# A change to a kernel

A Trainium2 kernel in Tile. Each change is traced through the code before it is run; then its result is given, and at the end why.

## The inputs

The reference program's inputs, by name, type and shape:

~~~text
x: float32 [32, 512, 128]
adj: float32 [32, 512, 512]
L0_gnn_W: float32 [128, 128]
L0_gnn_b: float32 [128]
L1_gnn_W_in: float32 [128, 128]
L1_gnn_b_in: float32 [128]
L1_gnn_W_out: float32 [128, 128]
L1_gnn_b_out: float32 [128]
L1_gnn_W_node: float32 [128, 128]
L1_gnn_b_node: float32 [128]
L1_gnn_W_upd: float32 [128, 384]
L1_gnn_b_upd: float32 [128]
L2_gnn_ws0: float32 [128, 128]
L2_gnn_bs0: float32 [128]
L2_gnn_wd0: float32 [128, 128]
L2_gnn_bd0: float32 [128]
L2_gnn_wn0: float32 [128, 128]
L2_gnn_bn0: float32 [128]
L2_gnn_wu0: float32 [384, 128]
L2_gnn_bu0: float32 [128]
L2_gnn_ws1: float32 [128, 128]
L2_gnn_bs1: float32 [128]
L2_gnn_wd1: float32 [128, 128]
L2_gnn_bd1: float32 [128]
L2_gnn_wn1: float32 [128, 128]
L2_gnn_bn1: float32 [128]
L2_gnn_wu1: float32 [384, 128]
L2_gnn_bu1: float32 [128]
L2_gnn_ws2: float32 [256, 128]
L2_gnn_bs2: float32 [128]
L2_gnn_wd2: float32 [256, 128]
L2_gnn_bd2: float32 [128]
L2_gnn_wn2: float32 [256, 128]
L2_gnn_bn2: float32 [128]
L2_gnn_wu2: float32 [384, 128]
L2_gnn_bu2: float32 [128]
L2_gnn_ws3: float32 [384, 128]
L2_gnn_bs3: float32 [128]
L2_gnn_wd3: float32 [384, 128]
L2_gnn_bd3: float32 [128]
L2_gnn_wn3: float32 [384, 128]
L2_gnn_bn3: float32 [128]
L2_gnn_wu3: float32 [384, 128]
L2_gnn_bu3: float32 [128]
L3_gnn_W_msg: float32 [128, 128]
L3_gnn_b_msg: float32 [128]
L3_gnn_W_ih: float32 [384, 128]
L3_gnn_b_ih: float32 [384]
L3_gnn_W_hh: float32 [384, 128]
L3_gnn_b_hh: float32 [384]
~~~

## The kernel

This version passes the check below. Parts that the changes do not touch are left out, as marked.

~~~python
import heapq
from contextlib import ExitStack
import numpy as np
import concourse.bacc as bacc
import concourse.bass as bass
import concourse.tile as tile
from concourse import mybir
from concourse._compat import with_exitstack
from concourse.bass_utils import run_bass_kernel_spmd
from concourse.masks import make_identity
F32 = mybir.dt.float32
AF = mybir.ActivationFunctionType
ALU = mybir.AluOpType
AX = mybir.AxisListType
P = 128
B, N, D = 32, 512, 128
NC = N // P
# ... lines 18 to 34 stand in the diff
W_L1_UPD = W_L1_NODE + D
W_L2 = []
_at = W_L1_UPD + 3 * D
for _k in L2_CHUNKS:
    W_L2.append((_at, _at + _k * 2 * D))
    _at += _k * 3 * D
W_L3_MSG = _at
W_L3_IH = W_L3_MSG + D
W_L3_HH = W_L3_IH + 3 * D
W_COLS = W_L3_HH + 3 * D
RAW_L2 = []
_at = 0
for _k in L2_CHUNKS:
    RAW_L2.append((_at, _at + _k * 3 * D))
    _at += (_k + 1) * 3 * D
# ... lines 50 to 58 stand in the diff
        self.uses = []
        self.left = 0
        self.slot = self.old = self.tile = None
    def ap(self):
        if self.tile is None:
            pool = self.plan.psum if self.kind == "bank" else self.plan.sb
            self.tile = pool.tile(list(self.shape), F32, name=self.name, tag=f"{self.kind}_{self.slot}", bufs=1)
        return self.tile
class Op:
    __slots__ = ("engine", "us", "land", "emit", "after", "next", "waits", "bufs", "batch", "rank", "later", "tail", "ready", "key", "yields", "opens", "closes")
class Plan:
# ... lines 70 to 74 left out
        self.sb, self.psum, self.places, self.kept = sb, psum, places, kept
        self.ops, self.tags = [], {}
        self.batch = 0
    def buf(self, kind, shape=(P, N), name=None):
        if kind in self.places:
            return Buf(self, f"{name or kind}_{self.batch}", kind, shape)
        made = self.tags.setdefault(kind, [])
        b = Buf(self, f"{kind}_{self.batch}", kind, shape)
        ring = RING.get(kind, SMALL)
        b.slot, b.old = len(made) % ring, made[-ring] if len(made) >= ring else None
        made.append(b)
        return b
    def bank(self, name):
        return self.buf("bank", name=f"ps_{name}")
    def op(self, engine, us, emit, reads=(), writes=(), kb=0.0, rank=None, later=0.0, yields=False, behind=()):
        o = Op()
        o.engine, o.us, o.land, o.emit, o.batch, o.rank, o.later = engine, us, 0.0, emit, self.batch, rank, later
        o.yields, o.opens, o.closes = yields, 0, 0
        if kb:
            o.us = max(self.ISSUE, kb / self.RATE)
            o.land = self.TRANSFER + kb / self.ALONE - o.us
        o.after, o.next, o.bufs = dict.fromkeys(behind, True), [], []
        for group, written in ((reads, False), (writes, True)):
            for item in group:
                buf, part = item if isinstance(item, tuple) else (item, None)
                if written and buf.old is not None:
                    for other, _, _ in buf.old.uses:
                        o.after[other] = True
                for other, p, w in buf.uses:
                    if (w or written) and other is not o and (part is None or p is None or part & p):
                        o.after[other] = True
                buf.uses.append((o, part, written))
                if buf not in o.bufs:
                    o.bufs.append(buf)
        self.ops.append(o)
        return o
    def way(self, first, last):
        first.opens += 1
        last.closes += 1
# ... lines 114 to 136 left out
        def event(at, what, o=None):
# ... lines 138 to 194 left out
    WARM, COLD, RISE, SHORT = 0.2225, 0.428, 3.5, 0.7
    def kept_warm(self, done, product, begin):
        banks = {x for o in done for x in o.bufs if x.kind == "bank"}
        out, at, cold = [], begin, self.RISE
        for o in done:
            if o.engine == "PE":
# ... lines 201 to 208 left out
                at = o.ready + o.us
# ... lines 210 to 216 left out
def gnn_stack(
# ... lines 218 to 223 left out
    raw: bass.AP,
    bcol: bass.AP,
    brow: bass.AP,
    out: bass.AP,
):
    nc = tc.nc
    const = ctx.enter_context(tc.tile_pool(name="const", bufs=1))
# ... lines 231 to 237 stand in the diff
    rf_sb = const.tile([P, len(ROW_OF) * 2 * D], F32, name="rf_sb")
    b1_sb = const.tile([P, 2], F32, name="b1_sb")
    cf_sb = const.tile([P, len(L2_CHUNKS)], F32, name="cf_sb")
    t_sb = const.tile([P, T_COLS], F32, name="t_sb")
    cg_sb = const.tile([P, 4], F32, name="cg_sb")
    ident = const.tile([P, P], F32, name="ident")
    neg_half = const.tile([P, 2 * NC], F32, name="neg_half")
    def wt(col, n=D):
        return w_sb[:, col:col + n]
# ... lines 247 to 253 stand in the diff
        return 0.07 + n / 1920
    def t_act(n, pointers=0):
        return 0.09 + 0.093 * pointers + n / 1150
    def t_pool(n):
        return 0.15 + n / 450
    def t_pow(n):
        return 0.45 + 0.157 * n
    def op(*args, **kwargs):
        return plan.op(*args, **kwargs)
    def first(name):
        return FIRST.index(name) if name in FIRST else None
    def const_buf(name, ap):
        b = Buf(plan, name, name, None)
        b.tile, b.slot = ap, 0
        return b
    W1, W2F, W3, CS, RS, RF, CF, TS, ID, NH, CG, B1 = (const_buf(n, t) for n, t in (
        ("w1", w_sb), ("w2", w_sb), ("w3", w_sb), ("c_sb", c_sb), ("r_sb", r_sb), ("rf_sb", rf_sb),
        ("cf_sb", cf_sb), ("t_sb", t_sb), ("ident", ident), ("neg_half", neg_half), ("cg_sb", cg_sb), ("b1_sb", b1_sb)))
# ... lines 272 to 281 stand in the diff
        return W_L2[i][1] + n * D if k == 2 else W_L2[i][0] + (2 * n + k) * D
    def t15(k):
        return t_sb[:, FIFTEEN + k * D:FIFTEEN + (k + 1) * D]
    def setup():
# ... lines 286 to 294 stand in the diff
        op("SP", 0.5, lambda: nc.sync.dma_start(c_sb, bcol), [], [CS], kb=9, rank=first("c"))
# ... lines 296 to 305 stand in the diff
        raws = []
        for i in (0, 2, 3):
            lo, hi = RAW_L2[i][0], RAW_L2[i + 1][0] if i == 2 else RAW_COLS if i == 3 else RAW_L2[2][0]
            buf = plan.buf("s8", (P, NC, N), f"raw{i}")
            op("SP", 0.5, lambda buf=buf, lo=lo, hi=hi: nc.sync.dma_start(
                buf.ap().rearrange("p c n -> p (c n)")[:, :hi - lo], raw[:, lo:hi]), [], [buf], kb=(hi - lo) / 2, rank=first(f"raw{i}"))
            raws += [(buf, lo)] * (2 if i == 0 else 1)
        op("SP", 0.5, lambda: nc.sync.dma_start(w_sb[:, W_L3_MSG:], w[:, first_l2:]), [], [W3], kb=(W_COLS - W_L3_MSG) / 2)
        def block(i, col):
            buf, lo = raws[i]
            return buf.ap().rearrange("p c n -> p (c n)")[:, col - lo:col - lo + D]
        for i, (k, (proj, upd)) in enumerate(zip(L2_CHUNKS, RAW_L2, strict=True)):
            part = [0, 2] * k + [1] * k
            buf = raws[i][0]
            for lo in range(0, 3 * k, NC):
# ... lines 321 to 326 left out
                at = W_L2[i][0] + lo * D
# ... lines 328 to 331 left out
            for j in range(2):
# ... lines 333 to 336 left out
                mm(ps, lambda t, j=j: t[:, j * D:(j + 1) * D],
                   lambda c=c0 + j: c_sb[:, c:c + 1].to_broadcast([P, P]),
                   lambda i=i, c=upd + 2 * j * D: block(i, c), D, True, True, [buf, CS])
            mm(ps, lambda t: t[:, 2 * D:2 * D + 1], lambda i=i, c=upd + D: block(i, c),
               lambda c=c0 + 2: c_sb[:, c:c + 1], 1, True, True, [buf, CS])
            op("DVE", 0.08, lambda ps=ps, i=i, c=c0 + 3: nc.vector.tensor_add(
                cf_sb[:, i:i + 1], ps.ap()[:, 2 * D:2 * D + 1], c_sb[:, c:c + 1]), [ps, CS], [(CF, {i})])
            if i == 1:
                op("DVE", 0.08, lambda ps=ps: nc.vector.tensor_copy(b1_sb, ps.ap()[:, :2]), [ps], [B1])
# ... lines 346 to 353 stand in the diff
                return t_sb[:, at + k * D:at + (k + 1) * D]
            combine(0, lambda o, p=b12, q=b11: nc.vector.tensor_sub(o, wt(p), wt(q)), [wbuf])
# ... lines 356 to 362 stand in the diff
            def part(z):
                return (TS, {FIFTEEN + z}) if isinstance(z, int) else (W2F, {LAYER_OF[z[1]]})
            def emit():
                if how == "neg":
                    nc.vector.scalar_tensor_tensor(at(dst), at(x), -1.0, at(y), op0=ALU.mult, op1=ALU.subtract)
                else:
                    nc.vector.tensor_tensor(at(dst), at(x), at(y), op=ALU.add if how == "add" else ALU.subtract)
# ... lines 370 to 382 left out
        weigh((2, 1), (2, 1), (0, 1), "add")
        weigh((1, 2), (1, 2), (0, 2), "add")
        weigh((1, 2), (1, 2), (1, 1), "add")
    def program(b):
        plan.batch = b
        def buf(tag, shape=(P, N), name=None):
            return plan.buf(tag, shape, name)
# ... lines 390 to 395 stand in the diff
            xo = buf("s2", rows_shape, "xo")
            id_half = buf("s2", (P, NC, P), "id_half")
            for k, by in enumerate((0.5, -0.5)):
                op("DVE", t_ts(P), lambda k=k, by=by: nc.vector.tensor_scalar_mul(id_half.ap()[:, k, :], ident, by), [ID], [(id_half, {k})])
            ps = plan.bank("gate")
            mm(ps, lambda t: t, lambda: wt(W_L3_HH + 2 * D), lambda: h3T.ap(), N, True, True, [h3T, W3])
            op("ACT", t_act(N, 1), lambda ps=ps: nc.scalar.activation(hn.ap(), ps.ap(), AF.Identity, bias=cg_sb[:, 2:3], scale=0.5), [ps, CG], [hn])
            for k in range(2):
                s, part = slice(k * H, (k + 1) * H), {k}
# ... lines 405 to 409 left out
            for k in range(2):
                s, part = slice(k * H, (k + 1) * H), {k}
                ps_r, ps_n, ps_z, *ps_o = (plan.bank("gate") for _ in range(5))
                def gate(ps, lo, col, m, start, stop, mpart=None, s=s):
                    mm(ps, lambda t: t[:, lo:lo + H], lambda: wt(col), lambda: m.ap()[:, s], H, start, stop,
                       [(m, mpart) if mpart else m, W3], later=3.0 * k)
                def act(dst, src, fn, cg=None, reads=(), part=part, s=s, **kw):
                    bias = {} if cg is None else {"bias": cg_sb[:, cg:cg + 1]}
# ... lines 418 to 425 left out
                op("DVE", t_tt(H), lambda s=s: nc.vector.scalar_tensor_tensor(
                    u.ap()[:, s], rp.ap()[:, s], 1.0, hn.ap()[:, s], op0=ALU.add, op1=ALU.mult), [(rp, part), hn], [(u, part)])
                op("DVE", t_tt(H), lambda s=s, ps_n=ps_n: nc.vector.tensor_add(u.ap()[:, s], u.ap()[:, s], ps_n.ap()[:, :H]),
                   [(u, part), ps_n], [(u, part)])
                act(zp, lambda ps_z=ps_z: ps_z.ap()[:, :H], AF.Tanh, 1, [ps_z], scale=0.5)
                act(n, lambda s=s: u.ap()[:, s], AF.Tanh, 3, [(u, part)])
                op("DVE", t_tt(H), lambda s=s: nc.vector.scalar_tensor_tensor(
                    q.ap()[:, s], zp.ap()[:, s], 1.0, h3T.ap()[:, s], op0=ALU.add, op1=ALU.mult), [(zp, part), h3T], [(q, part)])
                op("DVE", t_tt(H), lambda s=s: nc.vector.scalar_tensor_tensor(
                    nw.ap()[:, s], zp.ap()[:, s], -1.0, n.ap()[:, s], op0=ALU.add, op1=ALU.mult), [(zp, part), (n, part)], [(nw, part)])
# ... lines 436 to 440 left out
                    op("DVE", t_tt(D), lambda c=2 * k + j, ps=ps_o[j]: nc.vector.tensor_add(
                        xo.ap()[:, c, :], x3.ap()[:, c, :], ps.ap()[:, :D]), [x3, ps_o[j]], [(xo, {2 * k + j})])
                op("SP", 0.4, lambda k=k: nc.sync.dma_start(out[b][:, 2 * k:2 * k + 2, :], xo.ap()[:, 2 * k:2 * k + 2, :]),
                   [(xo, {2 * k, 2 * k + 1})], [], kb=H / 2)
        xt, a, aT = buf("s2", rows_shape, "x"), buf("s8", (P, NC, N), "a"), buf("s8", (P, NC, N), "aT")
        sums = buf("sums", (P, 2 * NC))
        pieces = NC if b == 0 else 2
        def load(dst, src, kb, rank, behind=()):
# ... lines 449 to 464 left out
            op("DVE", 0.08, lambda: nc.vector.tensor_scalar_add(v8.ap()[:, 0:NC], mv.ap()[:, :, 1], LN_EPS), [mv], [(v8, {0})])
            return mv
        def normed_by_chunk(xin, out_tag):
            v8, inv, nb = buf("v8", (P, 2 * NC)), buf("sc", (P, 3 * NC)), buf("nb", (P, NC))
            mv = moments(xin, v8)
            op("POOL", t_pow(NC), lambda: nc.gpsimd.tensor_tensor(inv.ap()[:, :NC], v8.ap()[:, :NC], neg_half[:, :NC], op=ALU.pow),
               [(v8, {0}), NH], [(inv, {0})])
            h, stat = buf("s2", rows_shape, out_tag), sums
            for c in range(NC):
                at, mark = NC + c, 1 + c
                op("DVE", t_tt(N), lambda c=c: nc.vector.tensor_reduce(stat.ap()[:, c:c + 1], a.ap()[:, c, :], AX.X, ALU.add),
                   [(a, {c})], [(stat, {c})])
                op("DVE", 0.08, lambda c=c, at=at: nc.vector.tensor_scalar_add(v8.ap()[:, at:at + 1], stat.ap()[:, c:c + 1], 1.0),
                   [(stat, {c})], [(v8, {mark})])
                op("POOL", t_pow(1), lambda at=at: nc.gpsimd.tensor_tensor(
                    inv.ap()[:, at:at + 1], v8.ap()[:, at:at + 1], neg_half[:, :1], op=ALU.pow), [(v8, {mark}), NH], [(inv, {mark})])
                op("DVE", 0.08, lambda c=c: nc.vector.tensor_mul(
                    inv.ap()[:, 2 * NC + c:2 * NC + c + 1], inv.ap()[:, c:c + 1], inv.ap()[:, NC + c:NC + c + 1]),
                   [(inv, {0, mark})], [(inv, {mark + NC})])
                op("DVE", 0.08, lambda c=c: nc.vector.scalar_tensor_tensor(
                    nb.ap()[:, c:c + 1], mv.ap()[:, c, 0:1], -1.0, inv.ap()[:, 2 * NC + c:2 * NC + c + 1], op0=ALU.mult, op1=ALU.mult),
                   [mv, (inv, {mark + NC})], [(nb, {c})])
                op("ACT", t_act(D, 2), lambda c=c: nc.scalar.activation(
                    h.ap()[:, c, :], xin.ap()[:, c, :], AF.Relu, bias=nb.ap()[:, c:c + 1],
                    scale=inv.ap()[:, 2 * NC + c:2 * NC + c + 1]), [xin, (nb, {c}), (inv, {mark + NC})], [(h, {c})])
            return h, inv
        def normed(xin, out_tag, extra=None):
# ... lines 492 to 497 left out
            inv = buf("sc", (P, 3 * NC))
            op("POOL", t_pow(n), lambda: nc.gpsimd.tensor_tensor(inv.ap()[:, :n], v8.ap()[:, :n], neg_half[:, :n], op=ALU.pow),
               [v8, NH], [(inv, {0})])
            at = 0
            if extra:
                at = 2 * NC
                op("DVE", 0.08, lambda: nc.vector.tensor_mul(inv.ap()[:, at:at + NC], inv.ap()[:, 0:NC], inv.ap()[:, NC:2 * NC]),
                   [(inv, {0})], [(inv, {1})])
            nb = buf("nb", (P, NC))
            op("DVE", 0.08, lambda: nc.vector.scalar_tensor_tensor(nb.ap(), mv.ap()[:, :, 0], -1.0, inv.ap()[:, at:at + NC],
                                                                   op0=ALU.mult, op1=ALU.mult), [mv, inv], [nb])
            h = buf("s2", rows_shape, out_tag)
            for c in range(NC):
                op("ACT", t_act(D, 2), lambda c=c: nc.scalar.activation(
# ... lines 512 to 518 stand in the diff
                    "p c (b s) -> p c b s", b=NC) if len(m.shape) == 3 else m.ap().rearrange("p (c b s) -> p c b s", c=NC, b=NC)),
               [m], [blk])
            bounce = buf(f"turn_{name}", rows_shape)
            def away(k):
                if bounce.tile is None:
                    bounce.tile = dram.tile([P, NC, P], F32, name=bounce.name, tag=f"{bounce.kind}_{bounce.slot}", bufs=1)
                nc.sync.dma_start(bounce.tile[:, k, :].rearrange("(b s) n -> s b n", b=NC), blk.ap()[k * P // NC:(k + 1) * P // NC])
# ... lines 526 to 533 stand in the diff
        def transposed(h, name):
            if at_ends:
                ps, hT = plan.bank("t"), buf("s2", name=name)
                for c in range(NC):
                    op("PE", 0.109, lambda c=c: nc.tensor.transpose(ps.ap()[:, c * P:(c + 1) * P], h.ap()[:, c, :], ident),
                       [(h, {c}), ID], [(ps, {c})])
# ... lines 540 to 544 left out
        def aggregate(ps, feats, lo, m, start=True, stop=True):
            for c in range(NC):
                mm(ps, lambda t: t, lambda c=c: feats.ap()[:, c, lo:lo + D], lambda c=c: m.ap()[:, c, :], N,
                   start and c == 0, stop and c == NC - 1, [(feats, {c}), (m, {c})])
        def linear_t(ps, cols, rhs, wbuf, start=True, stop=True):
            for k, (col, r) in enumerate(zip(cols, rhs, strict=True)):
                mm(ps, lambda t: t, lambda col=col: wt(col), lambda r=r: r.ap(), N, start and k == 0,
                   stop and k == len(rhs) - 1, [r, wbuf])
        def linear_rows(ps, cols, lhs, wbuf):
            for c in range(NC):
                for k, (col, m) in enumerate(zip(cols, lhs, strict=True)):
                    mm(ps, lambda t, c=c: t[:, c * D:(c + 1) * D], lambda m=m, c=c: m.ap()[:, c * P:(c + 1) * P],
                       lambda col=col: wt(col), D, k == 0, k == len(lhs) - 1, [m, wbuf])
        def paired_rows(nodes, wcols, wbuf, bias, bbuf, col):
            sd = buf("s4", (P, NC, 2 * D), "sd")
            for h in range(NC // 2):
                ps = plan.bank("sd")
                for j in range(2):
                    c = 2 * h + j
                    for k, nk in enumerate(nodes):
                        mm(ps, lambda t, j=j: t[:, j * 2 * D:(j + 1) * 2 * D],
                           lambda nk=nk, c=c: nk.ap()[:, c * P:(c + 1) * P],
                           lambda k=k: wt(wcols + k * 2 * D, 2 * D), 2 * D, k == 0, k == len(nodes) - 1, [nk, wbuf])
                part = (sd, set(range(4 * h, 4 * h + 4)))
                op("DVE", t_tt(N), lambda ps=ps, h=h: nc.vector.tensor_add(
# ... lines 570 to 578 stand in the diff
            def half(m, k):
                return m.ap()[:, k * H:(k + 1) * H]
            def t(k):
                return t_sb[:, at + k * D:at + (k + 1) * D]
            def dve(o, a, b, reads, writes, sub=False, behind=()):
                op("DVE", t_tt(H), lambda: nc.vector.tensor_tensor(o(), a(), b(), op=ALU.subtract if sub else ALU.add), reads, writes, behind=behind)
# ... lines 585 to 596 left out
            def product(ps, k, lhs, rhs, reads, behind=()):
                for j in range(2):
                    op("PE", t_mm(D), lambda j=j: nc.tensor.matmul(
                        ps.ap()[:, k * H + j * D:k * H + (j + 1) * D], lhs()[:, j * P:(j + 1) * P], rhs(),
                        start=True, stop=True), reads, [ps], behind=behind)
# ... lines 602 to 608 left out
            op("DVE", t_tt(N), lambda: nc.vector.tensor_add(
                pair(dv)(), pair(ev)(), t_sb[:, None, None, at + 4 * D:at + 5 * D].to_broadcast([P, 2, 2, D])), [ev, (TS, {at + 4})], [dv])
# ... lines 611 to 619 left out
            op("DVE", t_tt(N), lambda: nc.vector.tensor_add(
                ev.ap(), bank_b.ap()[:, None, :H].to_broadcast([P, 2, H]), ev.ap()), [bank_b, ev], [ev])
# ... lines 622 to 626 left out
        def fifteen(f1, shares):
            H = N // 2
            if at_ends:
                pst, f1r = plan.bank("t"), buf("s2", rows_shape, "f1r")
                for c in range(NC):
                    op("PE", 0.109, lambda c=c: nc.tensor.transpose(pst.ap()[:, c * P:(c + 1) * P], f1.ap()[:, c * P:(c + 1) * P], ident),
                       [f1, ID], [(pst, {c})])
# ... lines 634 to 647 left out
            def half(m, i):
                return (lambda: m.ap()[:, i * H:(i + 1) * H]), (m, {i})
# ... lines 650 to 653 left out
            def bank_half(ps, i):
                return (lambda: ps.ap()[:, i * H:(i + 1) * H]), ps
            def dve(o, x, y, sub=False, n=H):
                op("DVE", t_tt(n), lambda: nc.vector.tensor_tensor(o[0](), x[0](), y[0](), op=ALU.subtract if sub else ALU.add), [x[1], y[1]], [o[1]])
            def kept(o, x):
                op("ACT", t_act(H), lambda: nc.scalar.copy(o[0](), x[0]()), [x[1]], [o[1]])
            def product(o, data, weight, wbuf, first):
                op("PE", t_mm(H), lambda: nc.tensor.matmul(o[0](), weight(), data[0](), start=first, stop=True, skip_group_check=True), [data[1], wbuf], [o[1]])
            def plain(k, o):
                return lambda: wt(third(k, o)), (W2F, {LAYER_OF[o]})
            def made(k):
                return lambda: t15(k), (TS, {FIFTEEN + k})
# ... lines 666 to 672 left out
            op("DVE", t_tt(N), lambda: nc.vector.tensor_add(
                col.ap().rearrange("p (k n) -> p k n", k=2), ge.ap()[:, :, :H], ge.ap()[:, :, H:]), [ge], [col])
# ... lines 675 to 677 left out
            A, Bc, C, E, Dc, F = (bank_half(banks[k], i) for k, i in ((0, 0), (1, 0), (2, 0), (2, 1), (3, 0), (3, 1)))
# ... lines 679 to 701 left out
            op("DVE", t_tt(H), lambda: nc.vector.scalar_tensor_tensor(
                result(0, 2)[0](), E[0](), -1.0, yv[0](), op0=ALU.mult, op1=ALU.subtract), [E[1], yv[1]], [result(0, 2)[1]])
# ... lines 704 to 711 left out
            dve(result(1, 0), bb, A, True)
            product(Bc, src(2, 1), *plain(2, 1), False)
            dve(result(1, 1), np8, Bc, True)
            product(F, src(2, 0), *made(5), False)
            dve(result(0, 1), v, F, True)
            for k in range(2):
# ... lines 718 to 725 stand in the diff
                op("ACT", 0.73, lambda c=c: nc.scalar.activation(
                    sq.ap(), a.ap()[:, c, :], AF.Copy, accum_out=sums.ap()[:, c:c + 1]), [(a, {c})], [sq, (sums, {c})])
            op("DVE", 0.08, lambda: nc.vector.tensor_scalar_add(v8.ap()[:, NC:], sums.ap()[:, :NC], 1.0), [(sums, set(range(NC)))], [(v8, {1})])
        hr, inv0 = normed_by_chunk(xt, "h") if b < 1 else normed(xt, "h", degree)
        diag = buf("s2", rows_shape, "diag")
# ... lines 731 to 749 stand in the diff
        linear_rows(ps0, [W_L0], [agg], (W1, {0}))
        z, y = buf("s2", name="z"), buf("s2", name="y")
        for c in range(NC):
            op("DVE", t_tt(D, 1), lambda c=c: nc.vector.scalar_tensor_tensor(
                z.ap()[:, c * D:(c + 1) * D], ps0.ap()[:, c * D:(c + 1) * D], inv0.ap()[:, NC + c:NC + c + 1],
                r_sb[:, R_L0:R_L0 + D], op0=ALU.mult, op1=ALU.add), [ps0, inv0, (RS, {0})], [(z, {c})])
        tt(y, lambda: nc.vector.scalar_tensor_tensor(y.ap(), z.ap(), 0.01, z.ap(), op0=ALU.mult, op1=ALU.max), N, [z])
        x1 = buf("s2", rows_shape, "xr")
        tt(x1, lambda: nc.vector.tensor_add(flat(x1), flat(xt), y.ap()), N, [xt, y])
        h1, _ = normed(x1, "h")
# ... lines 760 to 763 left out
        zn, en, node = (buf("s2", name=k) for k in ("zn", "en", "node"))
        op("ACT", t_act(N, 1), lambda: nc.scalar.activation(en.ap(), psn.ap(), AF.Exp, bias=c_sb[:, C_L1_NODE:C_L1_NODE + 1]), [psn, CS], [en])
        op("ACT", t_act(N, 1), lambda: nc.scalar.activation(zn.ap(), psn.ap(), AF.Identity, bias=c_sb[:, C_L1_NODE:C_L1_NODE + 1]), [psn, CS], [zn])
        op("DVE", t_ts(N), lambda: nc.vector.tensor_scalar(en.ap(), en.ap(), 1.0, -1.0, op0=ALU.min, op1=ALU.add), [en], [en])
        tt(node, lambda: nc.vector.tensor_max(node.ap(), zn.ap(), en.ap()), N, [zn, en])
        rep = buf("s4", (P, NC, 2 * D), "rep")
        for h in range(2):
            s, part, halves = slice(2 * h, 2 * h + 2), {2 * h, 2 * h + 1}, set(range(4 * h, 4 * h + 4))
            op("ACT", t_act(N), lambda s=s: nc.scalar.activation(rep.ap()[:, s, :], io.ap()[:, s, :], AF.Exp), [(io, halves)], [(rep, part)])
            op("DVE", t_ts(N), lambda s=s: nc.vector.tensor_scalar(rep.ap()[:, s, :], rep.ap()[:, s, :], 1.0, -1.0, op0=ALU.min, op1=ALU.add),
               [(rep, part)], [(rep, part)])
            op("DVE", t_tt(N), lambda s=s: nc.vector.tensor_max(rep.ap()[:, s, :], rep.ap()[:, s, :], io.ap()[:, s, :]),
               [(rep, part), (io, halves)], [(rep, part)])
        psi = plan.bank("agg")
        aggregate(psi, rep, 0, aT)
        agg_in = buf("s2", name="agg_in")
        op("ACT", t_act(N), lambda: nc.scalar.copy(agg_in.ap(), psi.ap()), [psi], [agg_in])
        pso = plan.bank("agg")
        aggregate(pso, rep, D, a)
# ... lines 783 to 795 stand in the diff
            op("ACT", 0.73, lambda c=c: nc.scalar.activation(
                sq.ap(), aT.ap()[:, c, :], AF.Copy, accum_out=sums.ap()[:, NC + c:NC + c + 1]), [(aT, {c})], [sq, (sums, {NC + c})])
            for s, m in ((0, a), (1, aT)):
                op("ACT", 0.73, lambda c=c, s=s, m=m: nc.scalar.activation(
                    sq.ap(), m.ap()[:, c, :], AF.Square, accum_out=stat.ap()[:, s * NC + c:s * NC + c + 1]), [(m, {c})], [sq, (stat, {s * NC + c})])
        inv, invT = buf("inv", (P, 32)), buf("invT", (P, 32))
        op("POOL", 0.2, lambda: nc.gpsimd.memset(inv.ap()[:, 4 * NC:], 0.0), [], [(inv, {2})])
        op("DVE", 0.08, lambda: nc.vector.tensor_scalar_max(stat.ap(), stat.ap(), NORM_EPS * NORM_EPS), [stat], [stat])
# ... lines 804 to 810 left out
        def spread(to, k):
            d = bounce.tile
            nc.sync.dma_start(to.ap().rearrange("p s n -> p (s n)"),
                              bass.AP(tensor=d.tensor, offset=d.offset + k * 2 * N, ap=[[0, P], [1, 2 * N]]))
# ... lines 815 to 821 left out
        h2, _ = normed(x2, "h")
        f0 = transposed(h2, "f0")
        f = f0
        def of_halves(t):
            return (lambda k, o: t.ap()[:, 2 * k:2 * k + 2, o * D:(o + 1) * D]), (lambda k, o: (t, {4 * k + o, 4 * k + 2 + o}))
        for i, (wsd, wn) in enumerate(W_L2):
            f_new = buf("s2", name=f"f{i + 1}")
            if i == 1:
                share([second_features])
                to, *later = fifteen(f, shares)
                op("ACT", t_act(N, 1), lambda to=to, f_new=f_new: nc.scalar.activation(f_new.ap(), to.ap(), AF.Tanh, bias=cf_sb[:, 1:2]),
                   [to, (CF, {1})], [f_new])
                f = f_new
# ... lines 835 to 841 stand in the diff
            linear_t(ps, [wn, wn + 2 * D] if i == 3 else [wn], [f, f0] if i == 3 else [f], (W2F, {i}), stop=False)
            order = [(0, 0), (1, 1), (1, 0), (0, 1)] if i == 3 else [(0, 0), (1, 0), (0, 1), (1, 1)]
            for h, o in order:
                m, lo = ((aT, 0), (a, D))[o]
                for c in (2 * h, 2 * h + 1):
                    mm(ps, lambda t: t, lambda c=c, lo=lo, sd=sd: sd.ap()[:, c, lo:lo + D], lambda c=c, m=m: m.ap()[:, c, :], N,
                       False, (h, o) == order[-1] and c % 2 == 1, [(sd, {2 * c + o}), (m, {c})])
            to = ps
            if i == 2:
                third_started = plan.ops[-1]
            if i > 1:
                to = later[i - 2]
                op("DVE", t_tt(N), lambda ps=ps, to=to: nc.vector.tensor_add(to.ap(), ps.ap(), to.ap()), [ps, to], [to])
            end = op("ACT", t_act(N, 1), lambda to=to, i=i, f_new=f_new: nc.scalar.activation(f_new.ap(), to.ap(), AF.Tanh, bias=cf_sb[:, i:i + 1]),
                     [to, (CF, {i})], [f_new])
            if i == 0:
                second_features = end
# ... lines 859 to 882 stand in the diff
        mT = buf("s2", name="mT")
        if b == B - 1:
            gates_turned(x3, h3T, msg, aT2, mT)
            return
# ... lines 887 to 921 stand in the diff
        for _ in range(n):
            nc.tensor.matmul(ps[:, :P], ident, ident, start=True, stop=True)
    setup()
# ... lines 925 to 928 left out
def kernel(**inputs):
# ... lines 930 to 940 left out
            raw += [s.T, d.T]
        raw += [n.T for n in rows(g[f"L2_gnn_wn{i}"])] + rows(g[f"L2_gnn_wu{i}"])
    cols = [g["L1_gnn_b_node"]]
# ... lines 944 to 951 stand in the diff
        "adjt": by_partition(g["adj"].transpose(0, 2, 1)),
        "w": np.ascontiguousarray(np.concatenate(w, axis=1)),
        "raw": np.ascontiguousarray(np.concatenate(raw, axis=1)),
        "bcol": np.ascontiguousarray(np.stack(cols, axis=1)),
        "brow": np.ascontiguousarray(np.concatenate(line)),
# ... lines 957 to 964 left out
~~~

## The check

Each version is built for the chip and then run in the instruction-level simulator with its race detector on. The run must end, and the outputs must be finite and agree with the reference within bounds. A version can fail by a data race, a semaphore race, a deadlock, NaN or inf, wrong values, a read of memory that it has not written, or a refusal by the build. The simulator fills memory that was never written with NaN and refuses most reads of bytes that still belong to an earlier tile. Tile gives a tile its slot at its first write; tiles of one tag take their slots in the order in which the code first writes them, while other ready work may be reordered; a deadlock over slots is found when the kernel is built.

## Change 1, to the kernel above

~~~diff
--- before.py
+++ after.py
@@ -18,17 +18,16 @@
 LN_EPS = 1e-5
 NORM_EPS = 1e-12
 L2_CHUNKS = (1, 1, 2, 3)
-PERIOD = 35.0
-ENDING = 1.5
+PERIOD = 37.0
+ENDING = -3.5
 SMALL = 8
-OWN = 32
 FIRST = ["x0", "a0", "aT0", "c", "raw0", "w1", "r1", "raw2", "raw3", "x1", "a1", "aT1", "x2", "a2", "aT2"]
-SEVEN = {"last": 0 * 5 * D, "gates": 1 * 5 * D}
-FIFTEEN = 5 * D * len(SEVEN)
+GATES = 5 * D
+FIFTEEN = GATES + 4 * D
 T_COLS = FIFTEEN + 6 * D
 LAYER_OF = (2, 3, 1)
 ROW_OF = {0: 0, 2: 1, 3: 2}
-RING = {"inv": 4, "invT": 4}
+RING = {"inv": 4, "invT": 4, "turn_turned": 16}
 W_L0 = 0
 W_L1_IO = W_L0 + D
 W_L1_NODE = W_L1_IO + 2 * D
@@ -50,9 +49,10 @@
 RAW_COLS = _at
 C_L1_NODE, C_L2 = 0, 1
 C_L3 = C_L2 + 4 * len(L2_CHUNKS)
-C_COLS = C_L3 + 6
-R_L0, R_L1_IO, R_L1_UPD, R_L3_MSG, R_L3_G, R_L3_HRZ = (k * D for k in (0, 1, 3, 4, 5, 9))
-R_COLS = 9 * D
+C_L1_UPD = C_L3 + 6
+C_COLS = C_L1_UPD + 1
+R_L0, R_L1_IO, R_L3_MSG = (k * D for k in (0, 1, 3))
+R_COLS = 4 * D
 class Buf:
     def __init__(self, plan, name, kind, shape):
         self.plan, self.name, self.kind, self.shape = plan, name, kind, shape
@@ -231,7 +231,7 @@
     sb = ctx.enter_context(tc.tile_pool(name="sb", bufs=1))
     psum = ctx.enter_context(tc.tile_pool(name="psum", bufs=1, space=bass.MemoryType.PSUM))
     dram = ctx.enter_context(tc.tile_pool(name="dram", bufs=1, space=bass.MemoryType.DRAM))
-    plan = Plan(sb, psum, {"bank": 8, "s2": 39, "s4": 5, "s8": 9}, {"bank": 0, "s2": 5, "s4": 0, "s8": 0})
+    plan = Plan(sb, psum, {"bank": 8, "s2": 36, "s4": 5, "s8": 10}, {"bank": 0, "s2": 4, "s4": 0, "s8": 0})
     w_sb = const.tile([P, W_COLS], F32, name="w_sb")
     c_sb = const.tile([P, C_COLS], F32, name="c_sb")
     r_sb = const.tile([P, R_COLS], F32, name="r_sb")
@@ -247,7 +247,7 @@
     def along(buf_ap, col, n, reps):
         return buf_ap[:, None, col:col + n].to_broadcast([P, reps, n])
     def t_mm(n):
-        return n * 0.00166 + 0.0085
+        return n * 0.00166 + (0.0123 if n <= P else 0.0094)
     def t_tt(n, pointers=0):
         return 0.065 + 0.058 * pointers + n / 960
     def t_ts(n):
@@ -272,10 +272,8 @@
     def mm(ps, out_of, lhs, rhs, n, start, stop, reads, later=0.0):
         op("PE", t_mm(n), lambda: nc.tensor.matmul(out_of(ps.ap()), lhs(), rhs(), start=start, stop=stop),
            reads, [ps], later=later)
-    def blocks(site):
-        if site == "gates":
-            return [c + k * D for c in (W_L3_HH, W_L3_IH) for k in range(2)], W3, (r_sb, R_L3_G), (RS, {2})
-        return [W_L2[3][0] + (2 * k + o) * D for k in (2, 0) for o in range(2)], (W2F, {3}), (rf_sb, ROW_OF[3] * 2 * D), RF
+    LAST = [W_L2[3][0] + (2 * k + o) * D for k in (2, 0) for o in range(2)]
+    BOTH = [c + k * D for c in (W_L3_HH, W_L3_IH) for k in range(2)]
     def third(k, o):
         i = LAYER_OF[o]
         n = 0 if i == 1 else 1
@@ -286,9 +284,8 @@
         op("POOL", 1.0, lambda: make_identity(nc, ident), [], [ID])
         op("POOL", 0.2, lambda: nc.gpsimd.memset(neg_half, -0.5), [], [NH])
         first_l2 = W_L2[0][0]
-        def spread(lo, hi, to=None):
-            return lambda: nc.sync.dma_start(
-                r_sb[:, lo:hi] if to is None else to.ap()[:, :hi - lo], bass.AP(tensor=brow.tensor, offset=brow.offset + lo, ap=[[0, P], [1, hi - lo]]))
+        def spread(lo, hi):
+            return lambda: nc.sync.dma_start(r_sb[:, lo:hi], bass.AP(tensor=brow.tensor, offset=brow.offset + lo, ap=[[0, P], [1, hi - lo]]))
         op("AQ", 0.5, lambda: nc.scalar.dma_start(w_sb[:, :D], w[:, :D]), [], [(W1, {0})], kb=64)
         op("AQ", 0.5, lambda: nc.scalar.dma_start(
             r_sb[:, :D], bass.AP(tensor=brow.tensor, offset=brow.offset, ap=[[0, P], [1, D]])), [], [(RS, {0})], kb=64)
@@ -296,10 +293,6 @@
         op("SP", 0.5, lambda: nc.sync.dma_start(w_sb[:, D:first_l2], w[:, D:first_l2]), [], [(W1, {1})], kb=(first_l2 - D) / 2, rank=first("w1"))
         op("SP", 0.5, spread(D, R_L3_MSG), [], [(RS, {1})], kb=(R_L3_MSG - D) / 2, rank=first("r1"))
         op("SP", 0.5, spread(R_L3_MSG, R_COLS), [], [(RS, {2})], kb=(R_COLS - R_L3_MSG) / 2)
-        hrz = plan.buf("s2", (P, N), "hrz")
-        op("SP", 0.5, spread(R_L3_HRZ, R_L3_HRZ + 2 * D, hrz), [], [hrz], kb=D)
-        op("DVE", 0.4, lambda: nc.vector.tensor_add(r_sb[:, R_L3_G:R_L3_G + 2 * D], r_sb[:, R_L3_G:R_L3_G + 2 * D], hrz.ap()[:, :2 * D]),
-           [(RS, {2}), hrz], [(RS, {2})])
         op("DVE", 0.08, lambda: nc.vector.tensor_copy(cg_sb[:, 2:4], c_sb[:, C_L3 + 2:C_L3 + 4]), [CS], [CG])
         op("DVE", 0.08, lambda: nc.vector.tensor_add(cg_sb[:, 0:2], c_sb[:, C_L3:C_L3 + 2], c_sb[:, C_L3 + 4:C_L3 + 6]), [CS], [CG])
         op("DVE", 0.08, lambda: nc.vector.tensor_scalar_mul(cg_sb[:, 0:3], cg_sb[:, 0:3], 0.5), [CG], [CG])
@@ -346,8 +339,7 @@
             else:
                 op("ACT", t_act(2 * D), lambda ps=ps, r=ROW_OF[i]: nc.scalar.copy(
                     rf_sb[:, r * 2 * D:(r + 1) * 2 * D], ps.ap()[:, :2 * D]), [ps], [RF])
-        for site, at in SEVEN.items():
-            (b11, b12, b21, b22), wbuf, (bias, c), bbuf = blocks(site)
+        for at, (b11, b12, b21, b22), wbuf in ((0, LAST, (W2F, {3})), (GATES, BOTH, W3)):
             def combine(k, fn, reads, at=at):
                 op("DVE", t_tt(D), lambda: fn(t_sb[:, at + k * D:at + (k + 1) * D]), reads, [(TS, {at + k})])
             def t(k, at=at):
@@ -356,7 +348,8 @@
             combine(1, lambda o, p=b22, t=t: nc.vector.tensor_sub(o, wt(p), t(0)), [wbuf, (TS, {at})])
             combine(2, lambda o, p=b22, q=b12: nc.vector.tensor_sub(o, wt(p), wt(q)), [wbuf])
             combine(3, lambda o, p=b21, t=t: nc.vector.tensor_sub(o, wt(p), t(1)), [wbuf, (TS, {at + 1})])
-            combine(4, lambda o, m=bias, c=c: nc.vector.tensor_sub(o, m[:, c:c + D], m[:, c + D:c + 2 * D]), [bbuf])
+        m, c = rf_sb, ROW_OF[3] * 2 * D
+        op("DVE", t_tt(D), lambda: nc.vector.tensor_sub(t_sb[:, 4 * D:5 * D], m[:, c:c + D], m[:, c + D:c + 2 * D]), [RF], [(TS, {4})])
         def weigh(dst, x, y, how):
             def at(z):
                 return t15(z) if isinstance(z, int) else wt(third(*z))
@@ -390,6 +383,64 @@
         def flat(t):
             return t.ap().rearrange("p c d -> p (c d)")
         rows_shape = (P, NC, D)
+        def tt(dst, fn, n, reads):
+            return op("DVE", t_tt(n), fn, reads, [dst])
+        def gates(h3T, mT):
+            H = N // 2
+            (b11, _, b21, b22), bank = BOTH, {}
+            s12, s34 = (buf("s2", name=k) for k in ("s12", "s34"))
+            hn, r, z, p1, d, n, y, w = (buf("s2", name=k) for k in ("hn", "r", "z", "p1", "d", "n", "y", "w"))
+            def half(m, k):
+                return (lambda: m.ap()[:, k * H:(k + 1) * H]), (m, {k})
+            def bank_half(name, k):
+                ps = bank[name]
+                return (lambda: ps.ap()[:, k * H:(k + 1) * H]), ps
+            def dve(o, x, y, sub=False):
+                op("DVE", t_tt(H), lambda: nc.vector.tensor_tensor(o[0](), x[0](), y[0](), op=ALU.subtract if sub else ALU.add), [x[1], y[1]], [o[1]])
+            def product(o, data, weight, wbuf, first):
+                op("PE", t_mm(H), lambda: nc.tensor.matmul(o[0](), weight(), data[0](), start=first, stop=True, skip_group_check=True), [data[1], wbuf], [o[1]])
+            def plain(col):
+                return lambda: wt(col), W3
+            def made(k):
+                return lambda: t_sb[:, GATES + k * D:GATES + (k + 1) * D], (TS, {GATES + k})
+            h0, h1, m0, m1 = half(h3T, 0), half(h3T, 1), half(mT, 0), half(mT, 1)
+            s1, s2, s3, s4 = half(s12, 0), half(s12, 1), half(s34, 0), half(s34, 1)
+            dve(s3, h0, h1, True)
+            bank["n"] = plan.bank("gate")
+            mm(bank["n"], lambda t: t, lambda: wt(W_L3_HH + 2 * D), h3T.ap, N, True, True, [h3T, W3])
+            op("ACT", t_act(N, 1), lambda: nc.scalar.activation(hn.ap(), bank["n"].ap(), AF.Identity, bias=cg_sb[:, 2:3], scale=0.5), [bank["n"], CG], [hn])
+            dve(s1, h1, m1)
+            dve(s2, s1, h0, True)
+            dve(s4, m0, s2, True)
+            for k in "abc":
+                bank[k] = plan.bank("seven")
+            A, Bc, C = bank_half("a", 0), bank_half("b", 0), bank_half("c", 0)
+            P1, D1, E1 = half(p1, 0), half(d, 0), half(d, 1)
+            product(A, h0, *plain(b11), True)
+            op("ACT", t_act(H), lambda: nc.scalar.copy(P1[0](), A[0]()), [A[1]], [P1[1]])
+            product(Bc, s2, *made(1), True)
+            product(C, s1, *made(0), True)
+            dve(D1, Bc, P1)
+            product(A, m0, *plain(b21), False)
+            op("ACT", t_act(H, 1), lambda: nc.scalar.activation(half(r, 0)[0](), A[0](), AF.Tanh, bias=cg_sb[:, 0:1], scale=0.5), [A[1], CG], [(r, {0})])
+            product(Bc, s3, *made(2), False)
+            dve(E1, Bc, P1)
+            dve(half(z, 1), C, E1)
+            product(Bc, m1, *made(3), False)
+            dve(half(r, 1), Bc, P1)
+            op("ACT", t_act(H, 1), lambda: nc.scalar.activation(half(r, 1)[0](), half(r, 1)[0](), AF.Tanh, bias=cg_sb[:, 0:1], scale=0.5), [(r, {1}), CG], [(r, {1})])
+            product(C, s4, *plain(b22), False)
+            dve(half(z, 0), C, D1)
+            op("ACT", t_act(N, 1), lambda: nc.scalar.activation(z.ap(), z.ap(), AF.Tanh, bias=cg_sb[:, 1:2], scale=0.5), [z, CG], [z])
+            bank["i"] = plan.bank("gate")
+            mm(bank["i"], lambda t: t, lambda: wt(W_L3_IH + 2 * D), mT.ap, N, True, True, [mT, W3])
+            tt(hn, lambda: nc.vector.scalar_tensor_tensor(hn.ap(), r.ap(), 1.0, hn.ap(), op0=ALU.add, op1=ALU.mult), N, [r, hn])
+            tt(n, lambda: nc.vector.tensor_add(n.ap(), hn.ap(), bank["i"].ap()), N, [hn, bank["i"]])
+            op("ACT", t_act(N, 1), lambda: nc.scalar.activation(n.ap(), n.ap(), AF.Tanh, bias=cg_sb[:, 3:4]), [n, CG], [n])
+            tt(w, lambda: nc.vector.tensor_sub(w.ap(), h3T.ap(), n.ap()), N, [h3T, n])
+            tt(w, lambda: nc.vector.scalar_tensor_tensor(w.ap(), z.ap(), 1.0, w.ap(), op0=ALU.add, op1=ALU.mult), N, [z, w])
+            tt(y, lambda: nc.vector.scalar_tensor_tensor(y.ap(), w.ap(), 0.5, n.ap(), op0=ALU.mult, op1=ALU.add), N, [w, n])
+            return y
         def gates_turned(x3, h3T, msg, aT2, mT):
             H = N // 2
             hn, rp, zp, u, n, q, nw = (buf("s2", name=k) for k in ("hn", "rp", "zp", "u", "n", "q", "nw"))
@@ -512,7 +563,7 @@
                     h.ap()[:, c, :], xin.ap()[:, c, :], AF.Relu, bias=nb.ap()[:, c:c + 1],
                     scale=inv.ap()[:, at + c:at + c + 1]), [xin, nb, inv], [(h, {c})])
             return h, inv
-        def turned(m, name):
+        def turned(m, name, quiet=False):
             blk, mT = buf("s2", rows_shape, "blk"), buf("s2", rows_shape, name)
             op("DVE", t_tt(N), lambda: nc.vector.transpose(
                 blk.ap().rearrange("p b (c r) -> p c b r", c=NC), m.ap().rearrange(
@@ -526,8 +577,22 @@
             for k in range(NC):
                 op("SP", 0.4, lambda k=k: away(k), [blk], [(bounce, {k})], kb=64)
             back = op("SP", 0.4, lambda: nc.sync.dma_start(mT.ap(), bounce.tile), [bounce], [mT], kb=256)
-            plan.way(m.uses[0][0], back)
+            if not quiet:
+                plan.way(m.uses[0][0], back)
             return mT
+        def added_rows(x, m, quiet=False):
+            o = buf("s2", rows_shape, "xr")
+            if at_ends:
+                ps = plan.bank("t")
+                for c in range(NC):
+                    op("PE", 0.109, lambda c=c: nc.tensor.transpose(ps.ap()[:, c * P:(c + 1) * P], m.ap()[:, c * P:(c + 1) * P], ident),
+                       [m, ID], [(ps, {c})])
+                tt(o, lambda: nc.vector.tensor_add(flat(o), ps.ap(), flat(x)), N, [x, ps])
+            else:
+                t = turned(m, "last" if quiet else "turned", quiet)
+                tt(o, lambda: nc.vector.tensor_add(o.ap().rearrange("p c (a r) -> p c a r", a=NC), turned_cols(t), x.ap().rearrange("p c (a r) -> p c a r", a=NC)),
+                   N, [x, t])
+            return o
         def turned_cols(mT):
             return mT.ap().rearrange("p a (c r) -> p c a r", c=NC)
         at_ends = b < 2 or b >= B - 1
@@ -570,9 +635,9 @@
                     sd.ap()[:, 2 * h:2 * h + 2, :], ps.ap().rearrange("p (j v) -> p j v", j=2),
                     along(bias, col, 2 * D, 2)), [ps, bbuf], [part])
             return sd
-        def seven(site, x1, x2, dst, part, behind):
-            at = SEVEN[site]
-            (b11, b12, b21, b22), wbuf, (bias, bc), bbuf = blocks(site)
+        def seven(x1, x2, dst, part, behind):
+            at = 0
+            (b11, b12, b21, b22), wbuf, (bias, bc), bbuf = LAST, (W2F, {3}), (rf_sb, ROW_OF[3] * 2 * D), RF
             H = N // 2
             s13, s24, ev, dv, xx = (buf("s2", (P, 2, H), k) for k in ("s13", "s24", "ev", "dv", "xx"))
             bank_a, bank_b, bank_c, bank_d = (plan.bank("seven") for _ in range(4))
@@ -718,8 +783,6 @@
                 op("DVE", t_tt(N, 1), lambda k=k: nc.vector.scalar_tensor_tensor(
                     f2p.ap(), shares.ap()[:, k, :], b1_sb[:, k:k + 1], f2p.ap(), op0=ALU.mult, op1=ALU.add), [shares, B1, f2p], [f2p])
             return f2p, c2, c3
-        def tt(dst, fn, n, reads, engine="DVE"):
-            return op(engine, t_tt(n), fn, reads, [dst])
         def degree(v8):
             sq = buf("s2", name="sq")
             for c in range(NC):
@@ -731,19 +794,26 @@
         def own(k, n):
             t = aT.ap()
             blocks = bass.AP(tensor=t.tensor, offset=t.offset + k * (N + P), ap=[list(t.ap[0]), [N + P, n], [1, P]])
-            own_engine.tensor_tensor(diag.ap()[:, k:k + n, :], blocks, ident[:, None, :].to_broadcast([P, n, P]), op=ALU.add)
-        n = NC if b else 1
-        own_engine, own_name = (nc.vector, "DVE") if b < OWN else (nc.gpsimd, "POOL")
-        for k in range(0, NC, n):
-            op(own_name, t_tt(n * P) if b < OWN else t_pool(n * P), lambda k=k, n=n: own(k, n), [(aT, set(range(k, k + n))), ID], [(diag, set(range(k, k + n)))])
+            return blocks, ident[:, None, :].to_broadcast([P, n, P])
+        def own_blocks():
+            return own(0, NC)[0]
+        if b:
+            op("ACT", t_act(N), lambda: nc.scalar.copy(diag.ap(), own_blocks()), [aT], [diag])
+            op("DVE", t_tt(N), lambda: nc.vector.tensor_tensor(own_blocks(), diag.ap(), own(0, NC)[1], op=ALU.add), [diag, ID], [aT])
+        else:
+            for k in range(NC):
+                op("DVE", t_tt(P), lambda k=k: nc.vector.tensor_tensor(diag.ap()[:, k:k + 1, :], *own(k, 1), op=ALU.add), [(aT, {k}), ID], [(diag, {k})])
         psh = plan.bank("agg")
-        for c in range(NC):
+        for c in range(NC if b == 0 else 0):
             for lo, hi in ((0, c * P), (c * P, (c + 1) * P), ((c + 1) * P, N)):
                 if lo == hi:
                     continue
                 mm(psh, lambda t, lo=lo, hi=hi: t[:, lo:hi], lambda c=c: hr.ap()[:, c, :],
                    (lambda c=c: diag.ap()[:, c, :]) if lo == c * P else (lambda c=c, lo=lo, hi=hi: aT.ap()[:, c, lo:hi]),
                    hi - lo, c == 0 and lo == 0, c == NC - 1 and hi == N, [(hr, {c}), (diag if lo == c * P else aT, {c})])
+        if b:
+            aggregate(psh, hr, 0, aT)
+            op("ACT", t_act(N), lambda: nc.scalar.copy(own_blocks(), diag.ap()), [diag], [aT])
         agg = buf("s2", name="agg")
         op("ACT", t_act(N), lambda: nc.scalar.copy(agg.ap(), psh.ap()), [psh], [agg])
         ps0 = plan.bank("lin")
@@ -783,13 +853,10 @@
         agg_out = buf("s2", name="agg_out")
         op("ACT", t_act(N), lambda: nc.scalar.copy(agg_out.ap(), pso.ap()), [pso], [agg_out])
         psu = plan.bank("upd")
-        linear_rows(psu, [W_L1_UPD, W_L1_UPD + D, W_L1_UPD + 2 * D], [agg_in, node, agg_out], (W1, {1}))
-        u1, y1 = buf("s2", name="u1"), buf("s2", name="y1")
-        tt(u1, lambda: nc.vector.tensor_add(u1.ap().rearrange("p (c v) -> p c v", c=NC), psu.ap().rearrange("p (c v) -> p c v", c=NC),
-                                            along(r_sb, R_L1_UPD, D, NC)), N, [psu, (RS, {1})])
-        op("ACT", t_act(N), lambda: nc.scalar.activation(y1.ap(), u1.ap(), AF.Tanh), [u1], [y1])
-        x2 = buf("s2", rows_shape, "xr")
-        tt(x2, lambda: nc.vector.tensor_add(flat(x2), flat(x1), y1.ap()), N, [x1, y1])
+        linear_t(psu, [W_L1_UPD, W_L1_UPD + D, W_L1_UPD + 2 * D], [agg_in, node, agg_out], (W1, {1}))
+        y1 = buf("s2", name="y1")
+        op("ACT", t_act(N, 1), lambda: nc.scalar.activation(y1.ap(), psu.ap(), AF.Tanh, bias=c_sb[:, C_L1_UPD:C_L1_UPD + 1]), [psu, CS], [y1])
+        x2 = added_rows(x1, y1)
         stat = buf("stat2", (P, 2 * NC))
         sq = buf("s2", name="sq")
         for c in range(NC):
@@ -835,7 +902,7 @@
                 continue
             if i == 3:
                 sd = buf("s4", (P, NC, 2 * D), "sd")
-                seven("last", f0, f, *of_halves(sd), [third_started])
+                seven(f0, f, *of_halves(sd), [third_started])
             else:
                 sd = paired_rows([f], wsd, (W2F, {i}), rf_sb, RF, ROW_OF[i] * 2 * D)
             ps = plan.bank("agg")
@@ -859,24 +926,13 @@
             if i == 2:
                 third_features = end
             f = f_new
-        x3 = buf("s2", rows_shape, "xr")
-        if at_ends:
-            pst = plan.bank("t")
-            for c in range(NC):
-                op("PE", 0.109, lambda c=c: nc.tensor.transpose(pst.ap()[:, c * P:(c + 1) * P], f.ap()[:, c * P:(c + 1) * P], ident),
-                   [f, ID], [(pst, {c})])
-            tt(x3, lambda: nc.vector.tensor_add(flat(x3), flat(x2), pst.ap()), N, [x2, pst])
-        else:
-            f4 = turned(f, "f4r")
-            tt(x3, lambda: nc.vector.tensor_add(
-                x3.ap().rearrange("p c (a r) -> p c a r", a=NC), x2.ap().rearrange("p c (a r) -> p c a r", a=NC), turned_cols(f4)),
-               N, [x2, f4])
+        x3 = added_rows(x2, f)
         h3, _ = normed(x3, "h")
         h3T = transposed(h3, "hT")
         psm = plan.bank("msg")
         linear_rows(psm, [W_L3_MSG], [h3T], W3)
         msg = buf("s2", rows_shape, "msg")
-        messages = tt(msg, lambda: nc.vector.tensor_add(msg.ap(), psm.ap().rearrange("p (c v) -> p c v", c=NC), along(r_sb, R_L3_MSG, D, NC)),
+        tt(msg, lambda: nc.vector.tensor_add(msg.ap(), psm.ap().rearrange("p (c v) -> p c v", c=NC), along(r_sb, R_L3_MSG, D, NC)),
            N, [psm, (RS, {2})])
         aT2 = buf("s8", (P, NC, N), "aT2")
         load(aT2, adjt[b], 1024, "again", [third_features])
@@ -887,35 +943,8 @@
         psa = plan.bank("agg")
         aggregate(psa, msg, 0, aT2)
         op("ACT", t_act(N), lambda: nc.scalar.activation(mT.ap(), psa.ap(), AF.Tanh), [psa], [mT])
-        g, gn = buf("s4", (P, NC, 2 * D), "g"), buf("s4", (P, NC, 2 * D), "gn")
-        def fields(chunks, which):
-            return {2 * c + k for c in chunks for k in which}
-        seven("gates", h3T, mT, lambda k, o: g.ap()[:, 2 * k:2 * k + 2, o * D:(o + 1) * D],
-              lambda k, o: (g, fields((2 * k, 2 * k + 1), (o,))), [messages])
-        for h in range(2):
-            ps = plan.bank("gate")
-            for m, col, k in ((h3T, W_L3_HH + 2 * D, 1), (mT, W_L3_IH + 2 * D, 0)):
-                for j in range(2):
-                    blk, to = slice((2 * h + j) * P, (2 * h + j + 1) * P), slice((2 * j + k) * D, (2 * j + k + 1) * D)
-                    mm(ps, lambda t, to=to: t[:, to], lambda m=m, blk=blk: m.ap()[:, blk], lambda col=col: wt(col), D, True, True, [m, W3])
-            op("DVE", t_tt(N), lambda ps=ps, h=h: nc.vector.tensor_add(
-                gn.ap()[:, 2 * h:2 * h + 2, :], ps.ap().rearrange("p (j v) -> p j v", j=2), along(r_sb, R_L3_G + 2 * D, 2 * D, 2)),
-               [ps, RS], [(gn, fields((2 * h, 2 * h + 1), (0, 1)))])
-        for k in range(0, NC, 2):
-            s, part = slice(k, k + 2), (g, fields((k, k + 1), (0, 1)))
-            op("ACT", t_act(N), lambda s=s: nc.scalar.activation(g.ap()[:, s, :], g.ap()[:, s, :], AF.Tanh, scale=0.5), [part], [part])
-        def gate(k):
-            return (g if k < 2 else gn).ap()[:, :, k % 2 * D:(k % 2 + 1) * D]
-        def column(k):
-            return g if k < 2 else gn, fields(range(NC), (k % 2,))
-        u, n, q, w, xo = (buf("s2", rows_shape, k) for k in ("u", "n", "q", "w", "xo"))
-        tt(u, lambda: nc.vector.scalar_tensor_tensor(u.ap(), gate(0), 1.0, gate(3), op0=ALU.add, op1=ALU.mult), N, [column(0), column(3)])
-        tt(u, lambda: nc.vector.scalar_tensor_tensor(u.ap(), u.ap(), 0.5, gate(2), op0=ALU.mult, op1=ALU.add), N, [u, column(2)])
-        op("ACT", t_act(N), lambda: nc.scalar.activation(n.ap(), u.ap(), AF.Tanh), [u], [n])
-        tt(q, lambda: nc.vector.scalar_tensor_tensor(q.ap(), gate(1), 1.0, h3.ap(), op0=ALU.add, op1=ALU.mult), N, [column(1), h3])
-        tt(w, lambda: nc.vector.scalar_tensor_tensor(w.ap(), gate(1), -1.0, n.ap(), op0=ALU.add, op1=ALU.mult), N, [column(1), n])
-        tt(q, lambda: nc.vector.tensor_sub(q.ap(), q.ap(), w.ap()), N, [q, w])
-        tt(xo, lambda: nc.vector.scalar_tensor_tensor(xo.ap(), q.ap(), 0.5, x3.ap(), op0=ALU.mult, op1=ALU.add), N, [q, x3])
+        y = gates(h3T, mT)
+        xo = added_rows(x3, y, True)
         op("SP", 0.4, lambda: nc.sync.dma_start(out[b], xo.ap()), [xo], [], kb=256, yields=True)
     def idle_products(slot, n):
         ps = psum.tile([P, N], F32, name="ps_idle", tag=f"bank_{slot}", bufs=1)
@@ -944,8 +973,8 @@
     for i in range(4):
         cols += [g[f"L2_gnn_b{k}{i}"] for k in "sdnu"]
     ih, hh = g["L3_gnn_b_ih"], g["L3_gnn_b_hh"]
-    cols += [ih[:D], ih[D:2 * D], hh[2 * D:], ih[2 * D:], hh[:D], hh[D:2 * D]]
-    line = [g["L0_gnn_b"], g["L1_gnn_b_in"], g["L1_gnn_b_out"], g["L1_gnn_b_upd"], g["L3_gnn_b_msg"], ih, hh[2 * D:], hh[:2 * D]]
+    cols += [ih[:D], ih[D:2 * D], hh[2 * D:], ih[2 * D:], hh[:D], hh[D:2 * D], g["L1_gnn_b_upd"]]
+    line = [g["L0_gnn_b"], g["L1_gnn_b_in"], g["L1_gnn_b_out"], g["L3_gnn_b_msg"]]
     arrays = {
         "x": by_partition(g["x"]),
         "adj": by_partition(g["adj"]),
~~~

### Trace

1. The diff, hunk by hunk.
- Constants: `GATES` = 640, `FIFTEEN` = 1152, `T_COLS` = 1920; ring of `turn_turned` 16.
- `C_L1_UPD` = 23, `C_COLS` = 24; `R_COLS` = 512.
- Plan: s2 39→36, s8 9→10.
- `t_mm`: cost estimate.
- `blocks` becomes `LAST` and `BOTH`.
- setup: `hrz` load and add go; `combine(4)` becomes one `tensor_sub` into `t_sb[:, 512:640]`.
- New `gates`: fourteen names over s2, banks n, a, b, c, i.
- `turned(quiet)`, `added_rows`; `seven` is fixed to `at = 0`.
- `own`: for b > 0 the diagonal blocks of `aT` are changed in place and restored.
- L1 update through `linear_t`; x2, x3, xo through `added_rows`; host `cols` and `line`.

2. SBUF. An s2 slot is 2048 bytes, an s8 slot 8192. Pools change by −6144 + 8192 = +2048. `t_sb` goes 2048→1920 columns (−512 bytes), `r_sb` 1152→512 columns (−2560), `c_sb` +4. Net −1020 bytes per partition, so space does not grow. Whether 36 s2 places suffice is decided in the scheduler, lines 114 to 194, which are left out.

3. Indices. `C_L3` = 1 + 16 = 17; the host appends seven columns, 17 to 23, so `b_upd` lies at 23. `line` is b (128), b_in, b_out, b_msg: 512 values, `R_L3_MSG` = 384. `spread(128, 384)` and `spread(384, 512)` cover the rest of `r_sb`. In `t_sb`, LAST fills 0 to 512, the bias difference 512 to 640, BOTH 640 to 1152. Marks {0..3}, {4}, {640..643}, {1152..} are disjoint; `seven` reads `(TS, {at + 4})` = {4}, as written. The late-bound `m`, `c` are assigned last in the printed setup; `weigh` uses `at`, `x`, `y`.

4. The diagonal of `aT`, b > 0. `own(0, 4)` steps N + P = 640: blocks start at 0, 640, 1280, 1920, ending at 2048, the row's end. The ops run as follows:
- ACT `copy(diag, own_blocks())`: reads `[aT]`, writes `[diag]`. `diag` = original blocks.
- DVE `tensor_tensor(own_blocks(), diag, ident, add)`: `aT` blocks = original + I.
- `aggregate(psh, hr, 0, aT)`: four matmuls, start at c = 0, stop at c = 3.
- ACT `copy(own_blocks(), diag)`: writes `[aT]`.

Does `diag` hold the original at the restore? Its only writer on this branch is the first copy. Is the restore ordered after the matmuls? It writes `aT` with part None, so `(w or written) ... part is None` puts it behind every earlier use; later readers `(m, {c})` meet `p is None` with `w` true and wait for it. `degree` sums `a`, not `aT`; the `aT` sums come after the restore. The hand-built pattern keeps `t.ap[0]` as dim 0 and stays inside the row, as the Trainium skill's page "SBUF — State Buffer" requires for reads and writes. How Tile tracks a write through a hand-built pattern is not printed. For b = 0 the old split loop stands with `range(NC)`; for b > 0 it is `range(0)`.

5. The algebra of `gates`. Let a11 = h0, a12 = m0, a21 = h1, a22 = m1; b11 = Whr, b12 = Whz, b21 = Wir, b22 = Wiz. `combine(0)` has `p=b12, q=b11`: T0 = b12 − b11, T1 = b22 − b12 + b11, T2 = b22 − b12, T3 = b21 − T1. Also s1 = h1 + m1, s2 = s1 − h0, s3 = h0 − h1, s4 = m0 − s2.
- r0 = A = h0·b11 + m0·b21, the direct sum.
- D1 = s2·T1 + P1.
- E1 = s2·T1 + s3·T2 + P1.
- z1 = s1·T0 + E1. Coefficient of h1: T0 + T1 − T2 = b22 − b22 + b12 = b12. Of m1: T0 + T1 = b22. Of h0: −T1 + T2 + b11 = 0. Correct.
- r1 = s2·T1 + s3·T2 + m1·T3 + P1. h1: T1 − T2 = b11. m1: T1 + T3 = b21. h0: 0. Correct.
- z0 = s1·T0 + s4·b22 + s2·T1 + h0·b11. m0: b22. h1 and m1: T0 − b22 + T1 = 0. h0: b22 − T1 + b11 = b12. Correct.

6. Banks a, b, c. Each has one group in columns 0 to 256: first product `start=True`, later ones `start=False`. No second start clears bits in the bank. The Trainium skill's page "PSUM — Partial Sum Buffer" allows a synchronised read in the middle of a group. Is each partial read taken before the next product? `product` writes `[o[1]]`, the whole bank, so it waits for `P1`'s copy, `dve(D1, Bc, P1)`, `dve(E1, ...)` and `dve(half(z, 1), C, E1)` in turn. A is read by ACT only, Bc and C by DVE only; n by ACT, i by DVE. Each DVE op has one PSUM input. Only written columns are read.

7. Gate formulas. `cg_sb` 0 and 1 hold half of b_i + b_h for r and z, 2 holds half of b_hn, 3 holds b_in; features lie on partitions, so pointer biases fit. `hn` = 0.5(h·Whn + b_hn); (r' + 1)·hn = r·(…); n = tanh(that + bank i + b_in). w = (z' + 1)(h − n); y = 0.5w + n = z·h + (1 − z)n. The old code gave x3 + 0.5((z'+1)h − (z'−1)n), the same value. Both halves of r, z, d, s12, s34 are written before whole reads; `p1` half 1 is never read. `h3T.ap` and `mT.ap` are bound methods and need both to be Buf objects of shape (P, N): `half(m, i)` and `linear_rows` already slice them so; the turned branch of `transposed` is left out.

8. L1 update. `linear_t` gives Wᵀ·rhs, features on partitions, from `agg_in`, `node`, `agg_out`, each [128, 512] feature-major, since `linear_rows` sliced them as lhsT before. Three matmuls, start at k = 0, stop at k = 2. Bias column 23 is loaded by the `CS` DMA of the whole `bcol`.

9. `added_rows`. At ends (b = 0, 1, 31): four fp32 transposes fill 512 columns of one bank, then an add with one PSUM input. Otherwise `turned` takes the 2-D `m` through its `"p (c b s)"` branch, and the add uses the old `f4` views with operands swapped. `at_ends` and `turned_cols` are bound before the first call. Batch 31 returns through `gates_turned` before `gates`.

10. Bounce rings. `turn_turned` is made six times per batch for b = 2 to 30, ring 16, under three batches; `turn_last` once, ring 8, eight batches. Creation 16 (b = 4) reuses slot 0, and its `away` writes wait on all of `buf.old.uses`, the `back` read included. In `added_rows`, `plan.way(m.uses[0][0], back)` opens at the Tanh that writes y1 or f. Skipping it for `last` alters scheduler counts in omitted lines; data edges blk→bounce→mT stay declared.

11. Removed waits. `behind=[messages]` goes with the gates `seven`; `h3T` and `mT` reads carry their own edges. `hrz` wrote only dropped columns. `(RS, {1})` still serves `R_L1_IO`.

12. Weighing. No printed line shows a fault: indices, algebra and biases close, and space shrinks. The riskiest new access is the in-place write to the diagonal of `aT`, closed by the restore `op("ACT", ..., [diag], [aT])` ordered behind the aggregate. The remaining risk lies in the unprinted scheduler with 36 s2 places and in reading partial sums. The forecast is a pass.

Verdict before the run: it passes the check (chance of passing: 77 in 100).

### Result

The version deadlocked.

~~~text
DeadlockException: Deadlock detected!
Tile xr_0_537 (needed by I-538, InstTensorTensor from kernel.py::590) is waiting for a slot of tag 's2_26' of pool 'sb' (bufs=1); all of that tag's slots are held by y_0_248.
If the tiles on a line above must be live at the same time, raise bufs= for their tag or give some of them another tag.
  line 990, in kernel: with tile.TileContext(nc) as tc:
~~~

## Trying a fix

`xr_0_537` waits for tag `s2_26`, held by `y_0_248`. Line 590 is the `at_ends` add in `added_rows`, so the waiting tile is an output of that helper, likely x2 or x3. The low number 248 fits the layer-0 `y`. But the layer-0 lambdas look up `y.ap()` only at emission, after `program` has run, and the change's `y = gates(h3T, mT)` rebinds that same local. They therefore create and write the tile of the gates' `y`, in the slot planned for its late life. Tile keeps it until the gates' accesses end, and those depend on x2 and x3: a cycle. The repair can leave `y` bound to the layer-0 Buf. Passing the result straight to `added_rows` does so without touching layer 0 or adding a name. No other printed rebinding feeds a late lambda.

~~~diff
--- before.py
+++ after.py
@@ -944,6 +944,5 @@
         aggregate(psa, msg, 0, aT2)
         op("ACT", t_act(N), lambda: nc.scalar.activation(mT.ap(), psa.ap(), AF.Tanh), [psa], [mT])
-        y = gates(h3T, mT)
-        xo = added_rows(x3, y, True)
+        xo = added_rows(x3, gates(h3T, mT), True)
         op("SP", 0.4, lambda: nc.sync.dma_start(out[b], xo.ap()), [xo], [], kb=256, yields=True)
     def idle_products(slot, n):
~~~

With no second binding, the layer-0 lambdas write and read their own Buf, and the gates' tile is first written in `gates`, as the plan's edges assume. Buffers, operations and their order stay the same, so space and ring counts do not move. What the deadlock may have hidden is a fault in the left-out scheduler with 36 s2 places, or in the in-place diagonal writes of `aT`. Neither shows in printed code, so a pass is likely. Chance of passing: 88 in 100.

The patched version passed the check.

The run confirms that freeing the name `y` was enough; no chip ran it. The patch cures the fault, adds no order and gives up no part of the change. The printed code shows no other place to mend. The waiting tile can be named more closely: x3 is still read after `gates` has written its result, and the add that writes xo comes after the reads of that result, so neither can be the tile that the result waits for in a cycle. The tile is x2.

## Why change 1 failed

`Plan.op` stores `emit` and runs it later, so a lambda reads a name as last bound, while its `reads` and `writes` were taken at the call. The rule comes from the code. The original kernel bound `y` once in `program`, which protected the layer-0 lambdas. Every batch but the last rebinds the name; the message reports the cycle over the slot in batch 0, and it is found at build.

On a chip. The build stops while the instructions are being ordered, so no program exists and nothing reaches a chip.

The trace in hindsight. No step visited the line `y = gates(h3T, mT)` as an assignment. Step 3 checked late binding only in setup: "The late-bound `m`, `c` are assigned last in the printed setup". Step 7 followed `y` only as a value inside `gates`, and step 9 looked at the body of `added_rows` and at names bound before its first call; neither asked whether `program` already bound `y`. Searching `program` for each newly assigned name would have shown the clash.

Step 12's "No printed line shows a fault" is false. Its remaining risk, "36 s2 places", was misplaced: the patched version keeps the 36 places, the in-place diagonal and the partial-sum reads, and passes. Step 1's "fourteen names over s2" is a wrong count: `gates` makes ten s2 buffers, and seven further names, `s1` to `s4`, `P1`, `D1` and `E1`, are halves of four of them. The byte sum of step 2 (−1020) holds on recount.

To carry over. In a kernel that records operations as lambdas and emits them later, check every name that a change assigns in a function against all lambdas and nested functions there that look the name up when they run, not through a default argument. A rebinding to another buffer before they run makes the emitted instruction touch a different tile from the one its reads and writes declared.
